# A change to a kernel

A Trainium2 kernel in Tile. Each change is traced through the code before it is run; then its result is given, and at the end why.

## The inputs

From the reference program:

~~~python
kernel_name = 'mk_conv_preact_d4_conv_nchw192_6d5073'
~~~

The reference program's inputs, by name, type and shape:

~~~text
x: float32 [2, 192, 96, 96]
L0_conv_w_reduce: float32 [180, 192]
L0_conv_b_reduce: float32 [180]
L0_conv_w_offset: float32 [360, 180]
L0_conv_b_offset: float32 [360]
L0_conv_w_dcnw: float32 [180, 180, 3, 3]
L0_conv_b_dcnw: float32 [180]
L0_conv_w_dcnh: float32 [180, 180, 3, 3]
L0_conv_b_dcnh: float32 [180]
L0_conv_w_expand: float32 [192, 180]
L0_conv_b_expand: float32 [192]
L0_conv_w_attn: float32 [2, 180]
L0_conv_b_attn: float32 [2]
L1_conv_merge_w: float32 [192, 192, 1, 1]
L1_conv_merge_b: float32 [192]
L2_conv_Wk: float32 [192, 192]
L2_conv_Wv: float32 [192, 192]
L2_conv_Wr: float32 [192, 192]
L2_conv_Wo: float32 [192, 192]
L2_conv_ln_g: float32 [192]
L2_conv_ln_b: float32 [192]
L2_conv_w_decay: float32 [192]
L2_conv_u: float32 [192]
L3_conv_W_in: float32 [768, 192]
L3_conv_conv_w: float32 [384, 1, 4]
L3_conv_conv_b: float32 [384]
L3_conv_W_x: float32 [44, 384]
L3_conv_W_dt: float32 [384, 12]
L3_conv_b_dt: float32 [384]
L3_conv_A_log: float32 [384, 16]
L3_conv_D: float32 [384]
L3_conv_W_out: float32 [192, 384]
~~~

## The kernel

This version passes the check below. Parts that the changes do not touch are left out, as marked.

~~~python
from contextlib import ExitStack
import concourse.bass as bass
from concourse import mybir
from concourse.masks import make_identity
F32 = mybir.dt.float32
I32 = mybir.dt.int32
AF = mybir.ActivationFunctionType
ALU = mybir.AluOpType
AX = mybir.AxisListType
PSUM = bass.MemoryType.PSUM
DRAM = bass.MemoryType.DRAM
B, C, H, W = 2, 192, 96, 96
HW = H * W
P = 128
CH = 96
CM, MH = 180, 90
G, CG, KK = 10, 18, 9
NS = 2 * G * KK
PITCH = 106
FRAME = 4
CW = 194
QW = 98
REACH = 3
PS = 5
WS = PS + 2 * REACH
WN = WS * WS
NPS = 20
PT = 5
LT = PT * PS * PS
SW = NPS * PS + 2
SR = PS + 2
N512 = HW // 512
KCH = -(-G * KK * CG // P)
EPS = 1e-5
DI, NST, DTR = 384, 16, 12
ND = DI // P
def rows_of(ap, n):
    return bass.AP(ap.tensor, ap.offset, [[0, n], [1, ap.size()]])
def halves(ap):
    return ap.rearrange("(k p) t -> p k t", k=2)
class Net:
    def __init__(self, tc, ctx, ins):
        self.tc, self.nc, self.ins = tc, tc.nc, ins
        nc = self.nc
        self.const = ctx.enter_context(tc.tile_pool(name="const", bufs=1))
        self.dram = ctx.enter_context(tc.tile_pool(name="dram", bufs=1, space=DRAM))
# ... lines 47 to 51 left out
    def load(self, name, shape, src=None, pool=None):
        t = (pool or self.const).tile(shape, F32, name=f"sb_{name}")
        self.nc.sync.dma_start(out=t, in_=self.ins[name] if src is None else src)
        return t
# ... lines 56 to 59 left out
    def gn(self, layer, b, stats):
# ... lines 61 to 63 left out
        with tc.tile_pool(name=f"gn{layer}{b}", bufs=1) as sm, tc.tile_pool(
            name=f"gnp{layer}{b}", bufs=1, space=PSUM
        ) as ps:
# ... lines 67 to 69 left out
            pm = ps.tile([CH, 2], F32, name="pm")
# ... lines 71 to 73 left out
            d = sm.tile([CH, 2], F32, name="d")
            nc.vector.tensor_tensor(d, mv[:, :, 0], mean, ALU.subtract)
            nc.vector.tensor_tensor(d, d, d, ALU.mult)
            nc.vector.tensor_tensor(d, d, mv[:, :, 1], ALU.add)
            pv = ps.tile([CH, 2], F32, name="pv")
            nc.tensor.matmul(pv, self.gmat, d, start=True, stop=True)
            sd = sm.tile([CH, 2], F32, name="sd")
            nc.scalar.activation(sd, pv, AF.Sqrt, bias=self.eps[:CH])
# ... lines 82 to 89 left out
    def stats_of(self, src, layer):
        nc, tc = self.nc, self.tc
        out = []
        with tc.tile_pool(name=f"st{layer}", bufs=3) as sb:
            for b in range(B):
                stats = self.new_stats(layer, b)
                for n in range(0, N512, 3):
                    xt = sb.tile([CH, 2, 3 * 512], F32, name="xt")
                    nc.sync.dma_start(
                        out=xt, in_=halves(src[b])[:, :, n * 512 : (n + 3) * 512]
# ... lines 100 to 104 left out
                            )
                out.append(stats)
        return out
    def layer0(self, x, out):
        nc, tc, ins = self.nc, self.tc, self.ins
        stats = self.stats_of(x, 0)
        new = [self.new_stats(1, b) for b in range(B)]
        with ExitStack() as ctx:
            wp = ctx.enter_context(tc.tile_pool(name="w0", bufs=1))
            xr_d, xp_d, f_d = [], [], []
            for b in range(B):
                xr_d.append(self.dram.tile([CM, HW], F32, name=f"xr_d{b}"))
                xp_d.append(self.dram.tile([PITCH, PITCH, CW], F32, name=f"xp_d{b}"))
                f_d.append(self.dram.tile([2, CM, HW], F32, name=f"f_d{b}"))
            with tc.tile_pool(name="wr0", bufs=1) as wr:
                wred = self.load_halves("w_red", CM, wr)
                bred = self.load("b_red", [MH, 2], pool=wr)
                bredbc = self.load("b_red_row", [CH, CM], rows_of(ins["b_red_row"], CH), wr)
                zero = wr.tile([PITCH, 6 * CW], F32, name="zero")
                nc.vector.memset(zero, 0.0)
                for b in range(B):
# ... lines 126 to 150 stand in the diff
    def reduce0(self, b, x, gn, wred, bred, bredbc, zero, xr_d, xp_d):
        nc, tc = self.nc, self.tc
        R = 4
        T = R * W
        F = FRAME
        end = PITCH - F - W
        with tc.tile_pool(name=f"r0{b}", bufs=3) as sb, tc.tile_pool(
            name=f"r0p{b}", bufs=2, space=PSUM
        ) as ps:
            for y in (*range(F), *range(F + H, PITCH)):
                nc.scalar.dma_start(out=xp_d[y], in_=zero[:, :CW])
            nc.scalar.dma_start(
                out=xp_d[F : F + H, :F, :].rearrange("y x c -> y (x c)"), in_=zero[:H, : F * CW]
            )
            nc.scalar.dma_start(
                out=xp_d[F : F + H, F + W :, :].rearrange("y x c -> y (x c)"),
                in_=zero[:H, : end * CW],
            )
            for r in range(0, H, R):
                xt = sb.tile([CH, 2, T], F32, name="xt")
                nc.sync.dma_start(out=xt, in_=halves(x[b])[:, :, r * W : r * W + T])
# ... lines 172 to 174 left out
                xr = sb.tile([MH, 2, T], F32, name="xr")
                for m in range(2):
                    pr = ps.tile([MH, T], F32, name="pr")
                    for k in range(2):
                        nc.tensor.matmul(
                            pr, wred[:, k, m * MH : (m + 1) * MH], xn[:, k], start=k == 0, stop=k == 1
                        )
                    nc.scalar.activation(xr[:, m], pr, AF.Identity, bias=bred[:, m : m + 1])
                nc.sync.dma_start(
                    out=xr_d.rearrange("(k p) t -> p k t", k=2)[:, :, r * W : r * W + T], in_=xr
                )
                xk = sb.tile([W, R, CW], F32, name="xk")
                nc.gpsimd.memset(xk[:, :, CM:], 0.0)
                for i in range(R):
                    pk = ps.tile([W, CM], F32, name="pk")
                    for k in range(2):
                        nc.tensor.matmul(
                            pk, xn[:, k, i * W : (i + 1) * W], wred[:, k], start=k == 0, stop=k == 1
                        )
                    nc.vector.tensor_tensor(xk[:, i, :CM], pk, bredbc, ALU.add)
                nc.scalar.dma_start(
                    out=xp_d[F + r : F + r + R, F : F + W, :].rearrange("y x c -> x y c"), in_=xk
                )
# ... lines 198 to 215 stand in the diff
                lane,
                pattern=[[0, 1]],
                base=0,
                channel_multiplier=1,
# ... lines 220 to 226 stand in the diff
                    nc.vector.tensor_scalar(ge, v, float(step * i), None, ALU.is_ge)
                    nc.vector.tensor_tensor(out, out, ge, ALU.add)
            patch = tmp.tile([P, 1], F32, name="patch")
            count(patch, lane, PS * PS, PT + 1, 0.0)
            rest = tmp.tile([P, 1], F32, name="rest")
            nc.vector.scalar_tensor_tensor(
                rest, patch, float(-PS * PS), lane, ALU.mult, ALU.add
            )
            row = tmp.tile([P, 1], F32, name="row")
            count(row, rest, PS, PS, 0.0)
            nc.vector.scalar_tensor_tensor(
                place[:, 1:2], row, float(-PS), rest, ALU.mult, ALU.add
# ... lines 239 to 245 stand in the diff
        wd = wn.tile([P, 2, KK, 2, CM], F32, name="wd")
        wl = wn.tile([P, KK, CM], F32, name="wl")
        nc.gpsimd.memset(wd, 0.0)
        nc.gpsimd.memset(wl, 0.0)
        for cv in range(2):
            src = ins["w_dcn"][cv].rearrange("(g t c) o -> g c t o", g=G, t=KK)
            for g in range(G):
                at = g % 4 * 32
                if g < 8:
                    dst = wd[at : at + CG, cv, :, g // 4, :]
                else:
                    at += cv * 64
# ... lines 258 to 280 stand in the diff
                nc.gpsimd.memset(xs[:, :, :, 2 + W :], 0.0)
                if r0:
                    nc.gpsimd.memset(xs[:, :, :r0, 2 : 2 + W], 0.0)
                if r0 + n < SR:
                    nc.gpsimd.memset(xs[:, :, r0 + n :, 2 : 2 + W], 0.0)
                for k in range(2):
                    nc.sync.dma_start(
                        out=xs[:, k, r0 : r0 + n, 2 : 2 + W],
                        in_=xr_d[k * MH : (k + 1) * MH, lo * W : hi * W].rearrange(
                            "p (y x) -> p y x", x=W
                        ),
                    )
                return xs
            def shifted(ap, t, c0, n):
                ky, kx = t // 3, t % 3
                return ap[..., 2 - ky : 2 - ky + PS, c0 + 2 - kx : c0 + 2 - kx + n * PS].rearrange(
                    "p i (a j) -> p a i j", j=PS
                )
            def offsets(xs):
                ot = s1.tile([P, 5, NPS * PS * PS], F32, name="ot")
                for h in range(5):
                    n = min(2, KK - 2 * h)
                    pt = pst.tile([P, NPS * PS * PS], F32, name="pt")
                    for k in range(2):
# ... lines 305 to 311 stand in the diff
                                tile_position=(0, e * 64),
# ... lines 313 to 331 stand in the diff
                        if e < 2
                        else po[:LT, lo : lo + 40].unsqueeze(1),
# ... lines 334 to 378 stand in the diff
                    for q in range(m):
                        nc.tensor.transpose(
                            pt[:WN, q], sp[:LT, q0 + q], self.ident[:LT, :LT]
# ... lines 382 to 509 stand in the diff
            wp = ctx.enter_context(tc.tile_pool(name=f"w0f{b}", bufs=1))
            sb = ctx.enter_context(tc.tile_pool(name=f"d0{b}", bufs=1))
            pso = ctx.enter_context(tc.tile_pool(name=f"d0o{b}", bufs=1, space=PSUM))
            pst = ctx.enter_context(tc.tile_pool(name=f"d0t{b}", bufs=2, space=PSUM))
            psf = ctx.enter_context(tc.tile_pool(name=f"d0f{b}", bufs=2, space=PSUM))
            quad_d = self.dram.tile([QW * QW * G, 4 * CG], F32, name=f"quad_d{b}")
            woff = self.load(
                "w_off", [MH, 2, 2 * NS], ins["w_off"].rearrange("(k p) o -> p k o", k=2), wp
            )
            base = self.load("b_off", [P, 2 * NS], rows_of(ins["b_off"], P), wp)
            taps = self.load("c_taps", [P, 2 * NS], rows_of(ins["c_taps"], P), wp)
            nc.vector.tensor_tensor(base, base, taps, ALU.add)
            groups = self.load("c_groups", [P, NS], rows_of(ins["c_groups"], P), wp)
            wd = wp.tile([P, 2, KCH, CM], F32, name="wd")
            full = (KCH - 1) * P
            for cv in range(2):
                src = ins["w_dcn"][cv]
                nc.sync.dma_start(
                    out=wd[:, cv, : KCH - 1, :],
                    in_=src[:full].rearrange("(i p) o -> p i o", p=P),
                )
# ... lines 531 to 536 stand in the diff
                q = sb.tile([QW, 4, G, CG], F32, name="q")
                for i in range(2):
                    nc.sync.dma_start(
                        out=q[:, 2 * i : 2 * i + 2].rearrange("x j g c -> x j (g c)"),
                        in_=bass.AP(
                            xp_d.tensor,
                            xp_d.offset + ((i + corner) * PITCH + corner) * CW + y * (PITCH * CW),
                            [[CW, QW], [CW, 2], [1, CM]],
                        ),
                    )
                t = sb.tile([QW, G, 4, CG], F32, name="t")
                nc.vector.tensor_copy(t, q.rearrange("x k g c -> x g k c"))
                nc.sync.dma_start(
                    out=quad_d[bass.ds(y * (QW * G), QW * G)].rearrange("(x g) c -> x (g c)", g=G),
                    in_=t.rearrange("x g k c -> x (g k c)"),
                )
            with tc.For_i(0, HW // P, 1) as ti:
                xr = sb.tile([MH, 2, P], F32, name="xr")
                nc.sync.dma_start(
                    out=xr,
                    in_=xr_d.rearrange("(k p) t -> p k t", k=2)[:, :, bass.ds(ti * P, P)],
                )
                place = sb.tile([P, 2, 1], F32, name="place")
                nc.sync.dma_start(out=place, in_=ins["c_place"][:, :, bass.ds(ti, 1)])
                po = pso.tile([P, 2, NS], F32, name="po")
                pof = po.rearrange("p a s -> p (a s)")
                for k in range(2):
                    nc.tensor.matmul(pof, xr[:, k], woff[:, k], start=k == 0, stop=k == 1)
                pos = sb.tile([P, 2 * NS], F32, name="pos")
                for a in range(2):
                    nc.vector.scalar_tensor_tensor(
                        pos[:, a * NS : (a + 1) * NS],
                        po[:, a],
                        place[:, a],
                        base[:, a * NS : (a + 1) * NS],
# ... lines 572 to 574 left out
                nc.vector.tensor_scalar(pos, pos, 0.0, float(W + 1), ALU.max, ALU.min)
                whole = sb.tile([P, 2 * NS], I32, name="whole")
                nc.vector.tensor_copy(whole, pos)
                lo = sb.tile([P, 2, NS], F32, name="lo")
                lof = lo.rearrange("p a s -> p (a s)")
                nc.vector.tensor_copy(lof, whole)
                over = sb.tile([P, 2 * NS], F32, name="over")
                nc.vector.tensor_tensor(over, lof, pos, ALU.is_gt)
                nc.vector.tensor_tensor(lof, lof, over, ALU.subtract)
                d = sb.tile([P, 2, 2, NS], F32, name="d")
                nc.vector.tensor_tensor(
                    d[:, :, 1], pos.rearrange("p (a s) -> p a s", a=2), lo, ALU.subtract
                )
                nc.vector.tensor_scalar(d[:, :, 0], d[:, :, 1], -1.0, 1.0, ALU.mult, ALU.add)
                wt = sb.tile([P, 2, 2, NS], F32, name="wt")
# ... lines 590 to 600 left out
                idx = sb.tile([P, NS], I32, name="idx")
                nc.vector.scalar_tensor_tensor(idx, row, float(G), groups, ALU.mult, ALU.add)
                for cv in range(2):
                    g = sb.tile([P, S, 4 * CG], F32, name="g")
# ... lines 605 to 613 left out
                    w4 = wt.rearrange("p i j s -> p s (i j)")[:, cv * S : (cv + 1) * S]
                    nc.vector.tensor_tensor(
                        g4, g4, w4.unsqueeze(3).to_broadcast([P, S, 4, CG]), ALU.mult
# ... lines 617 to 620 left out
                    val = sb.tile([P, S, CG], F32, name="val")
                    nc.vector.tensor_tensor(val, g4[:, :, 0], g4[:, :, 1], ALU.add)
                    vf = val.rearrange("p s c -> p (s c)")
                    vT = sb.tile([P, KCH, P], F32, name="vT")
                    size = [min(P, S * CG - i * P) for i in range(KCH)]
                    for i0 in range(0, KCH, 4):
                        pt = pst.tile([P, 4, P], F32, name="pt")
                        n = min(4, KCH - i0)
                        for i in range(n):
                            c = size[i0 + i]
                            nc.tensor.transpose(
                                pt[:c, i, :], vf[:, (i0 + i) * P : (i0 + i) * P + c], self.ident
                            )
                        c = size[i0]
                        nc.scalar.copy(vT[:c, i0 : i0 + n, :], pt[:c, :n, :])
                    pf = psf.tile([MH, 2, P], F32, name="pf")
                    for m in range(2):
                        for i in range(KCH):
                            nc.tensor.matmul(
                                pf[:, m],
                                wd[: size[i], cv, i, m * MH : (m + 1) * MH],
                                vT[: size[i], i, :],
                                start=i == 0,
                                stop=i == KCH - 1,
                            )
                    f = sb.tile([MH, 2, P], F32, name="f")
                    for m in range(2):
                        nc.scalar.activation(
                            f[:, m], pf[:, m], AF.Identity, bias=bd[:, cv, m : m + 1]
                        )
# ... lines 651 to 662 stand in the diff
        with tc.tile_pool(name=f"e0{b}", bufs=3) as sb, tc.tile_pool(
            name=f"e0s{b}", bufs=1
        ) as sm, tc.tile_pool(name=f"e0p{b}", bufs=4, space=PSUM) as ps, tc.tile_pool(
# ... lines 666 to 674 stand in the diff
            )
            pl = pa.tile([CH, 2], F32, name="pl")
            for k in range(2):
                nc.tensor.matmul(pl, avg96[:, k], wat[:, k], start=k == 0, stop=k == 1)
            lg = sm.tile([CH, 2], F32, name="lg")
            nc.vector.tensor_tensor(lg, pl, bat, ALU.add)
            top = sm.tile([CH, 1], F32, name="top")
            nc.vector.tensor_tensor(top, lg[:, 0:1], lg[:, 1:2], ALU.max)
            nc.vector.tensor_scalar(lg, lg, top, None, ALU.subtract)
            nc.scalar.activation(lg, lg, AF.Exp)
            nc.vector.tensor_tensor(top, lg[:, 0:1], lg[:, 1:2], ALU.add)
            nc.vector.reciprocal(top, top)
            at = sm.tile([CH, 2], F32, name="at")
            nc.vector.tensor_scalar(at, lg, top, None, ALU.mult)
            for n in range(HW // T):
                cols = slice(n * T, (n + 1) * T)
                ft = sb.tile([MH, 2, 2, T], F32, name="ft")
                for cv in range(2):
                    nc.sync.dma_start(
                        out=ft[:, cv],
                        in_=f_d[cv].rearrange("(k p) t -> p k t", k=2)[:, :, cols],
                    )
                xt = sb.tile([CH, 2, T], F32, name="xt")
                nc.sync.dma_start(out=xt, in_=halves(x[b])[:, :, cols])
                mix = sb.tile([MH, 2, T], F32, name="mix")
                nc.scalar.activation(mix, ft[:, 1], AF.Copy, scale=at[:MH, 0:1])
                nc.vector.scalar_tensor_tensor(
                    mix, ft[:, 0], at[:MH, 1:2], mix, ALU.mult, ALU.add
                )
                y = sb.tile([CH, 2, T], F32, name="y")
                for m in range(2):
# ... lines 706 to 714 left out
                    nc.vector.scalar_tensor_tensor(
                        y[:, m], pe, bex[:, m : m + 1], xt[:, m], ALU.add, ALU.add
                    )
                    nc.vector.bn_stats(new[:, m, n, :], y[:, m])
                nc.scalar.dma_start(out=halves(out[b])[:, :, cols], in_=y)
    def layer1(self, x, out, stats):
        nc, tc = self.nc, self.tc
        R = 16
        T = R * W
        new = [self.new_stats(2, b) for b in range(B)]
        gns = [self.gn(1, b, stats[b]) for b in range(B)]
        with tc.tile_pool(name="w1", bufs=1) as wp, tc.tile_pool(
            name="l1", bufs=2
        ) as sb, tc.tile_pool(name="l1p", bufs=4, space=PSUM) as ps:
            wm = self.load_halves("w_merge", C, wp)
            bm = self.load("b_merge", [CH, 2], pool=wp)
            for b in range(B):
                for r in range(0, H, R):
                    lo, hi = max(r - 1, 0), min(r + R + 1, H)
# ... lines 734 to 767 left out
                    for i in range(T // 512):
                        cols = slice(i * 512, (i + 1) * 512)
# ... lines 770 to 794 left out
    def layer2(self, x, out, stats):
# ... lines 796 to 800 left out
        with ExitStack() as ctx:
            wp = ctx.enter_context(tc.tile_pool(name="w2", bufs=1))
            sb = ctx.enter_context(tc.tile_pool(name="l2", bufs=2))
            s1 = ctx.enter_context(tc.tile_pool(name="l2s", bufs=1))
            ps = ctx.enter_context(tc.tile_pool(name="l2p", bufs=4, space=PSUM))
            pn = ctx.enter_context(tc.tile_pool(name="l2n", bufs=1, space=PSUM))
            po = ctx.enter_context(tc.tile_pool(name="l2o", bufs=2, space=PSUM))
# ... lines 808 to 814 left out
            ones = wp.tile([CH, CH], F32, name="ones")
# ... lines 816 to 829 left out
            def wkv(m, xn, back, last):
# ... lines 831 to 857 left out
                b2 = sb.tile([CH, T], F32, name="b2")
# ... lines 859 to 883 left out
            def load(b, c):
                xt = sb.tile([CH, 2, T], F32, name="xt")
                nc.sync.dma_start(out=xt, in_=halves(x[b])[:, :, c * T : (c + 1) * T])
                xn = sb.tile([CH, 2, T], F32, name="xn")
                for k in range(2):
                    self.normalize(xn[:, k], xt[:, k], gns[b], k)
                return xt, xn
            def forward(b):
                last = [None, None]
# ... lines 893 to 899 left out
            def backward(b):
                last = [None, None]
                for c in reversed(range(NC)):
# ... lines 903 to 923 left out
                    for i in range(T // 512):
                        cols = slice(i * 512, (i + 1) * 512)
                        pm = pn.tile([CH, 512], F32, name="pm")
# ... lines 927 to 934 left out
                        pv = pn.tile([CH, 512], F32, name="pv")
# ... lines 936 to 971 left out
    def layer3(self, x, out, stats):
        nc, tc, ins = self.nc, self.tc, self.ins
        T = 768
        NH = 2
        TN = T // NH
        NC = HW // T
        gns = [self.gn(3, b, stats[b]) for b in range(B)]
        with ExitStack() as ctx:
            wp = ctx.enter_context(tc.tile_pool(name="w3", bufs=1))
            sb = ctx.enter_context(tc.tile_pool(name="l3", bufs=2))
            s1 = ctx.enter_context(tc.tile_pool(name="l3s", bufs=1))
            sc = ctx.enter_context(tc.tile_pool(name="l3c", bufs=3))
            dr = ctx.enter_context(tc.tile_pool(name="l3d", bufs=2, space=DRAM))
            ps = ctx.enter_context(tc.tile_pool(name="l3p", bufs=2, space=PSUM))
# ... lines 986 to 993 left out
            b2 = self.load("b_dt", [P, ND], pool=wp)
# ... lines 995 to 1002 left out
            def prepare(b, c):
# ... lines 1004 to 1008 left out
                us = sb.tile([P, ND, T], F32, name="us")
# ... lines 1010 to 1012 left out
                for d in range(ND):
                    xi = s1.tile([P, T + 3], F32, name="xi")
                    nc.scalar.copy(xi[:, 0:3], tail[:, d])
                    for j in range(2 * NH):
                        z, i = divmod(j, NH)
                        cols = slice(i * TN, (i + 1) * TN)
                        pe = ps.tile([P, TN], F32, name="pe")
                        at = z * DI + d * P
# ... lines 1021 to 1037 left out
                for i in range(NH):
                    cols = slice(i * TN, (i + 1) * TN)
# ... lines 1040 to 1053 left out
                for d in range(ND):
                    e = s1.tile([P, T], F32, name="e")
                    for i in range(NH):
                        cols = slice(i * TN, (i + 1) * TN)
# ... lines 1058 to 1073 left out
            def scan(c, n, got, acc):
                _, us, _, bc, dl, du = got
# ... lines 1076 to 1098 left out
            def finish(b, c, got, acc):
                xt, us, zs = got[:3]
                y = s1.tile([P, ND, T], F32, name="y")
                for d in range(ND):
                    for i in range(NH):
                        cols = slice(i * TN, (i + 1) * TN)
# ... lines 1105 to 1113 left out
                for i in range(NH):
                    cols = slice(i * TN, (i + 1) * TN)
# ... lines 1116 to 1130 left out
            got = prepare(*steps[0])
            for s, (b, c) in enumerate(steps):
# ... lines 1133 to 1139 left out
                got = then
def network(tc, ins, out):
    with ExitStack() as ctx:
        net = Net(tc, ctx, ins)
        x = ins["x"]
        xs = [net.dram.tile([B, C, HW], F32, name=f"x{i}_d") for i in range(1, 4)]
# ... lines 1146 to 1155 left out
    off = (2, G, KK, 2)
    place = np.arange(HW).reshape(-1, P).T
    tap = np.arange(2 * G * KK) % KK
    got = {
        "x": a["x"].reshape(B, C, HW),
        "w_red": l0["w_reduce"].T,
        "b_red": col(l0["b_reduce"], MH),
        "b_red_row": l0["b_reduce"],
        "w_off": l0["w_offset"].reshape(*off, CM).transpose(4, 3, 0, 1, 2).reshape(CM, 2 * NS),
# ... lines 1165 to 1208 left out
    ins = {
        k[3:]: nc.dram_tensor(k, v.shape, mybir.dt.from_np(v.dtype), kind="ExternalInput").ap()
        for k, v in arrays.items()
    }
# ... lines 1213 to 1217 left out
~~~

## The check

Each version is built for the chip and then run in the instruction-level simulator with its race detector on. The run must end, and the outputs must be finite and agree with the reference within bounds. A version can fail by a data race, a semaphore race, a deadlock, NaN or inf, wrong values, a read of memory that it has not written, or a refusal by the build. The simulator fills memory that was never written with NaN and refuses most reads of bytes that still belong to an earlier tile. Tile gives a tile its slot at its first write; tiles of one tag take their slots in the order in which the code first writes them, while other ready work may be reordered; a deadlock over slots is found when the kernel is built.

## Change 1, to the kernel above

~~~diff
--- before.py
+++ after.py
@@ -126,25 +126,25 @@
                     self.reduce0(
                         b, x, self.gn(0, b, stats[b]), wred, bred, bredbc, zero, xr_d[b], xp_d[b]
                     )
-            bd = self.load("b_dcn", [MH, 2, 2], pool=wp)
             far = wp.tile([1, B], I32, name="far")
-            sums = [wp.tile([MH, 2, 2, NPS], F32, name=f"sums{b}") for b in range(B)]
+            sums = [self.dram.tile([2, CM], F32, name=f"sums_d{b}") for b in range(B)]
             with tc.tile_pool(name="wn0", bufs=1) as wn:
                 con = self.near_constants(wn)
                 for b in range(B):
-                    self.near0(b, xr_d[b], xp_d[b], f_d[b], sums[b], far, con, bd)
+                    self.near0(b, xr_d[b], xp_d[b], f_d[b], sums[b], far, con)
             for b in range(B):
                 rv = nc.values_load(far[0:1, b : b + 1], min_val=0, max_val=1)
                 with tc.If(rv > 0):
-                    self.far0(b, xr_d[b], xp_d[b], f_d[b], sums[b], bd)
+                    self.far0(b, xr_d[b], xp_d[b], f_d[b], sums[b])
+            we = ctx.enter_context(tc.tile_pool(name="we0", bufs=1))
             wex = self.load(
-                "w_exp", [MH, 2, C], ins["w_exp"].rearrange("(k p) o -> p k o", k=2), wp
+                "w_exp", [MH, 2, C], ins["w_exp"].rearrange("(k p) o -> p k o", k=2), we
             )
-            bex = self.load("b_exp", [CH, 2], pool=wp)
+            bex = self.load("b_exp", [CH, 2], pool=we)
             wat = self.load(
-                "w_attn", [MH, 2, 2], ins["w_attn"].rearrange("(k p) o -> p k o", k=2), wp
+                "w_attn", [MH, 2, 2], ins["w_attn"].rearrange("(k p) o -> p k o", k=2), we
             )
-            bat = self.load("b_attn", [CH, 2], rows_of(ins["b_attn"], CH), wp)
+            bat = self.load("b_attn", [CH, 2], rows_of(ins["b_attn"], CH), we)
             for b in range(B):
                 self.expand0(b, x, out, f_d[b], sums[b], wex, bex, wat, bat, new[b])
         return new
@@ -198,18 +198,24 @@
     def near_constants(self, wn):
         nc, tc, ins = self.nc, self.tc, self.ins
         con = {}
-        woff = wn.tile([MH, 2, KK, 64], F32, name="woff")
+        woff = wn.tile([MH, 2, KK * 4 * G + 24], F32, name="woff")
         nc.vector.memset(woff, 0.0)
         with tc.tile_pool(name="wo0", bufs=1) as tmp:
             raw = self.load(
                 "w_off", [MH, 2, 2 * NS], ins["w_off"].rearrange("(k p) o -> p k o", k=2), tmp
             )
             for k in range(2):
-                nc.vector.tensor_copy(
-                    woff[:, k, :, : 4 * G], raw[:, k].rearrange("p (s t) -> p t s", t=KK)
-                )
+                for a in range(2):
+                    for cv in range(2):
+                        nc.vector.tensor_copy(
+                            woff[:, k, : KK * 4 * G].rearrange(
+                                "p (t a g c) -> p a c t g", t=KK, a=2, c=2
+                            )[:, a, cv],
+                            raw[:, k].rearrange("p (a c g t) -> p a c t g", a=2, c=2, t=KK)[
+                                :, a, cv
+                            ],
+                        )
         con["woff"] = woff
-        con["base"] = self.load("b_off", [P, 2 * NS], rows_of(ins["b_off"], P), wn)
         with tc.tile_pool(name="pl0", bufs=1) as tmp:
             lane = tmp.tile([P, 1], F32, name="lane")
             nc.gpsimd.iota(
@@ -220,7 +226,7 @@
                 allow_small_or_imprecise_dtypes=True,
             )
             ge = tmp.tile([P, 1], F32, name="ge")
-            place = wn.tile([P, 2], F32, name="place")
+            place = tmp.tile([P, 2], F32, name="place")
             def count(out, v, step, n, start):
                 nc.vector.memset(out, start)
                 for i in range(1, n):
@@ -239,7 +245,22 @@
             )
             nc.vector.tensor_scalar(place[:, 1:2], place[:, 1:2], float(REACH), None, ALU.add)
             nc.vector.tensor_scalar(place[:, 0:1], row, float(REACH), None, ALU.add)
-        con["place"] = place
+            raw = self.load("b_off", [P, 2 * NS], rows_of(ins["b_off"], P), tmp)
+            base = wn.tile([P, 2, NS], F32, name="base")
+            for a in range(2):
+                for cv in range(2):
+                    nc.vector.tensor_scalar(
+                        base[:, a].rearrange("p (g c t) -> p g c t", c=2, t=KK)[:, :, cv],
+                        raw.rearrange("p (a c g t) -> p a c g t", a=2, c=2, t=KK)[:, a, cv],
+                        place[:, a : a + 1],
+                        None,
+                        ALU.add,
+                    )
+        con["base"] = base.rearrange("p a s -> p (a s)")
+        step = wn.tile([P, WS], F32, name="step")
+        for w in range(WS):
+            nc.vector.memset(step[:, w : w + 1], float(w))
+        con["step"] = step
         ones = wn.tile([P, 1], F32, name="ones")
         nc.vector.memset(ones, 1.0)
         con["ones"] = ones
@@ -258,23 +279,35 @@
                     dst = wl[at : at + CG]
                 nc.sync.dma_start(out=dst, in_=src[g])
         con["wd"], con["wl"] = wd, wl
+        b1 = wn.tile([P, 2], F32, name="b1")
+        b2 = wn.tile([P, 1], F32, name="b2")
+        nc.vector.memset(b2, 0.0)
+        rest = CM - P
+        for cv in range(2):
+            src = ins["b_dcn"][:, cv]
+            nc.sync.dma_start(out=b1[:MH, cv : cv + 1], in_=src[:, 0:1])
+            nc.sync.dma_start(out=b1[MH:, cv : cv + 1], in_=src[: P - MH, 1:2])
+            nc.sync.dma_start(out=b2[cv * 64 : cv * 64 + rest], in_=src[P - MH :, 1:2])
+        con["b1"], con["b2"] = b1, b2
         return con
-    def near0(self, b, xr_d, xp_d, f_d, sums, far, con, bd):
+    def near0(self, b, xr_d, xp_d, f_d, sums, far, con):
         nc, tc = self.nc, self.tc
         with ExitStack() as ctx:
             sb = ctx.enter_context(tc.tile_pool(name=f"n0{b}", bufs=2))
             s1 = ctx.enter_context(tc.tile_pool(name=f"n0s{b}", bufs=1))
-            s3 = ctx.enter_context(tc.tile_pool(name=f"n0t{b}", bufs=3))
-            sv = ctx.enter_context(tc.tile_pool(name=f"n0v{b}", bufs=6))
-            pso = ctx.enter_context(tc.tile_pool(name=f"n0o{b}", bufs=1, space=PSUM))
+            ss = ctx.enter_context(tc.tile_pool(name=f"n0t{b}", bufs=5))
             pst = ctx.enter_context(tc.tile_pool(name=f"n0q{b}", bufs=3, space=PSUM))
+            s3 = ctx.enter_context(tc.tile_pool(name=f"n0u{b}", bufs=3))
             psv = ctx.enter_context(tc.tile_pool(name=f"n0w{b}", bufs=2, space=PSUM))
             psf = ctx.enter_context(tc.tile_pool(name=f"n0f{b}", bufs=1, space=PSUM))
-            most = s1.tile([P, 2 * NS], F32, name="most")
+            rest = CM - P
+            tot1 = s1.tile([P, 2, NPS], F32, name="tot1")
+            tot2 = s1.tile([P, NPS], F32, name="tot2")
+            most = s1.tile([P, 2, 4 * 2 * KK], F32, name="most")
             nc.vector.memset(most, 0.0)
             edge = FRAME - 1 - REACH
             def strip(i):
-                xs = sb.tile([MH, 2, SR, SW], F32, name="xs")
+                xs = s1.tile([MH, 2, SR, SW], F32, name="xs")
                 lo, hi = max(PS * i - 2, 0), min(PS * i + PS, H)
                 r0, n = lo - (PS * i - 2), hi - lo
                 nc.gpsimd.memset(xs[:, :, :, 0:2], 0.0)
@@ -305,7 +338,7 @@
                         for e in range(n):
                             nc.tensor.matmul(
                                 pt[e * 64 : e * 64 + 64],
-                                con["woff"][:, k, 2 * h + e],
+                                con["woff"][:, k, (2 * h + e) * 4 * G : (2 * h + e) * 4 * G + 64],
                                 shifted(xs[:, k], 2 * h + e, 0, NPS),
                                 start=k == 0,
                                 stop=k == 1,
@@ -313,19 +346,19 @@
                             )
                     nc.scalar.copy(ot[: n * 64, h], pt[: n * 64])
                 return ot
-            def hats(ot, j):
-                po = pso.tile([P, 512], F32, name="po")
+            def positions(ot, j):
+                po = pst.tile([P, 512], F32, name="pt")
                 for h in range(5):
                     n = 104 if h < 4 else 40
                     nc.tensor.transpose(
                         po[:LT, h * 104 : h * 104 + n], ot[:n, h, j * LT : (j + 1) * LT], self.ident[:n, :n]
                     )
-                off = sb.tile([P, 2 * NS], F32, name="off")
+                u = s3.tile([P, 2, NS], F32, name="u")
                 for e in range(3):
                     tap = slice(e, 8, 2) if e < 2 else slice(8, 9)
                     lo, n = (e * 64, 4) if e < 2 else (416, 1)
                     nc.vector.tensor_tensor(
-                        off[:LT].rearrange("p (s t) -> p t s", t=KK)[:, tap],
+                        u[:LT].rearrange("p a (s t) -> p t (a s)", t=KK)[:, tap],
                         po[:LT, : n * 104].rearrange("p (h w) -> p h w", w=104)[
                             :, :, lo : lo + 40
                         ]
@@ -334,45 +367,46 @@
                         con["base"][:LT].rearrange("p (s t) -> p t s", t=KK)[:, tap],
                         ALU.add,
                     )
-                u = sb.tile([P, 2 * NS], F32, name="u")
+                return u
+            def hats(u, g0, ng):
+                n = ng * 2 * KK
+                h = sb.tile([P, 2, 4 * 2 * KK, WS], F32, name="h")
+                hs = h[:LT, :, :n]
+                at = slice(g0 * 2 * KK, g0 * 2 * KK + n)
                 for a in range(2):
-                    nc.vector.tensor_scalar(
-                        u[:LT, a * NS : (a + 1) * NS],
-                        off[:LT, a * NS : (a + 1) * NS],
-                        con["place"][:LT, a : a + 1],
-                        None,
-                        ALU.add,
-                    )
-                h = s1.tile([P, WS, 2, NS], F32, name="h")
-                hf = h.rearrange("p w a s -> p w (a s)")
-                for w in range(WS):
-                    nc.vector.tensor_scalar(hf[:LT, w], u[:LT], float(w), None, ALU.subtract)
-                nc.scalar.activation(hf[:LT], hf[:LT], AF.Abs)
-                nc.vector.tensor_tensor(most[:LT], most[:LT], hf[:LT, WS // 2], ALU.max)
-                nc.scalar.activation(
-                    hf[:LT], hf[:LT], AF.Relu, bias=con["ones"][:LT], scale=-1.0
-                )
+                    nc.vector.tensor_tensor(
+                        hs[:, a],
+                        u[:LT, a, at].unsqueeze(2).to_broadcast([LT, n, WS]),
+                        con["step"][:LT].unsqueeze(1).to_broadcast([LT, n, WS]),
+                        ALU.subtract,
+                    )
+                    nc.scalar.activation(hs[:, a], hs[:, a], AF.Abs)
+                nc.vector.tensor_tensor(
+                    most[:LT, :, :n], most[:LT, :, :n], hs[..., WS // 2], ALU.max
+                )
+                for a in range(2):
+                    nc.scalar.activation(
+                        hs[:, a], hs[:, a], AF.Relu, bias=con["ones"][:LT], scale=-1.0
+                    )
                 return h
             def windows(i, j):
-                xw = sb.tile([P, PT, CW], F32, name="xw")
-                for a in range(PT):
+                xw = sb.tile([P, 2 * PT, CW], F32, name="xw")
+                for a in range(2 * PT):
                     y, x = PS * i + edge, PS * (j * PT + a) + edge
-                    nc.sync.dma_start(
-                        out=xw[:WN, a],
-                        in_=xp_d[y : y + WS, x : x + WS],
-                    )
+                    nc.sync.dma_start(out=xw[:WN, a], in_=xp_d[y : y + WS, x : x + WS])
                 return xw
-            def weigh(h, s0, n):
-                sp = s3.tile([P, 18, WN], F32, name="sp")
-                hy = h[:LT, :, 0, s0 : s0 + n].rearrange("p w s -> p s w")
-                hx = h[:LT, :, 1, s0 : s0 + n].rearrange("p w s -> p s w")
+            def weigh(h, g):
+                n = 2 * KK
+                sp = sb.tile([P, n, WN], F32, name="sp")
+                hy = h[:LT, 0, g * n : (g + 1) * n]
+                hx = h[:LT, 1, g * n : (g + 1) * n]
                 nc.vector.tensor_tensor(
-                    sp[:LT, :n].rearrange("p s (y x) -> p s y x", x=WS),
+                    sp[:LT].rearrange("p s (y x) -> p s y x", x=WS),
                     hy.unsqueeze(3).to_broadcast([LT, n, WS, WS]),
                     hx.unsqueeze(2).to_broadcast([LT, n, WS, WS]),
                     ALU.mult,
                 )
-                st = s3.tile([P, 18, LT], F32, name="st")
+                st = ss.tile([P, n, LT], F32, name="st")
                 for q0 in range(0, n, 4):
                     m = min(4, n - q0)
                     pt = pst.tile([P, 4, LT], F32, name="pt")
@@ -382,128 +416,122 @@
                         )
                     nc.scalar.copy(st[:WN, q0 : q0 + m], pt[:WN, :m])
                 return st
-            def sample(xw, sts, gs):
-                val = sv.tile([P, KK, PT, PS * PS], F32, name="val")
-                for a0 in range(0, PT, 2):
-                    m = min(2, PT - a0)
-                    pv = psv.tile([P, 2, 256], F32, name="pv")
-                    for a in range(m):
+            def sample(val, u, xw, j, g0):
+                ng = min(4, G - g0)
+                h = hats(u, g0, ng)
+                sts = [weigh(h, g) for g in range(ng)]
+                a = 0
+                while a < PT:
+                    m = 1 if len(sts) == 4 else min(2, PT - a)
+                    n = 2 * KK if len(sts) == 4 else KK
+                    w = n * PS * PS
+                    pv = psv.tile([P, 512], F32, name="pv")
+                    for e in range(m):
                         for q in range(4):
-                            st, at = sts[q]
+                            st = sts[q % len(sts)]
+                            g = g0 + q % len(sts)
+                            s0 = 0 if len(sts) == 4 else q // 2 * KK
+                            at = (a + e) * PS * PS
                             nc.tensor.matmul(
-                                pv[q * 32 : q * 32 + 32, a, : KK * PS * PS],
-                                xw[:WN, a0 + a, gs[q] * CG : gs[q] * CG + 32],
-                                st[
-                                    :WN,
-                                    at : at + KK,
-                                    (a0 + a) * PS * PS : (a0 + a + 1) * PS * PS,
-                                ],
+                                pv[q * 32 : q * 32 + 32, e * w : (e + 1) * w],
+                                xw[:WN, j * PT + a + e, g * CG : g * CG + 32],
+                                st[:WN, s0 : s0 + n, at : at + PS * PS],
                                 start=True,
                                 stop=True,
                                 tile_position=(0, q * 32),
                             )
+                    c0 = (j * PT + a) * PS * PS
                     nc.vector.tensor_copy(
-                        val[:, :, a0 : a0 + m].rearrange("p t a l -> p a t l"),
-                        pv[:, :m, : KK * PS * PS].rearrange("p a (t l) -> p a t l", t=KK),
-                    )
-                return val
-            def convolve(vals, last, fa, j):
-                pfs = []
-                for cv in range(2):
-                    pfs.append(psf.tile([P, 2, SR, PT * PS + 2], F32, name=f"pf{cv}"))
-                for cv in range(2):
-                    for m in range(2):
-                        for i in range(2):
-                            for t in range(KK):
-                                nc.tensor.matmul(
-                                    shifted(pfs[cv][:MH, m], t, 0, PT),
-                                    con["wd"][:, cv, t, i, m * MH : (m + 1) * MH],
-                                    vals[cv][i][:, t].rearrange("p a l -> p (a l)"),
-                                    start=m == 0 and i == 0 and t == 0,
-                                    stop=False,
-                                    skip_group_check=True,
-                                )
+                        val[:, :n, c0 : c0 + m * PS * PS].rearrange(
+                            "p s (e l) -> p e s l", e=m
+                        ),
+                        pv[:, : m * w].rearrange("p (e s l) -> p e s l", e=m, s=n),
+                    )
+                    a += m
+            def convolve(pfs, i, val):
+                first = i == 0
                 for m in range(2):
+                    cols = slice(0, P) if m == 0 else slice(P, CM)
                     for t in range(KK):
                         for cv in range(2):
-                            at = slice(cv * 64, cv * 64 + 64)
+                            to = pfs[cv] if m == 0 else pfs[2][cv * 64 : cv * 64 + rest]
+                            at = slice(cv * 64, cv * 64 + 64) if i == 2 else slice(0, P)
+                            wt = con["wl"][at, t] if i == 2 else con["wd"][:, cv, t, i]
                             nc.tensor.matmul(
-                                shifted(pfs[cv][:MH, m], t, 0, PT),
-                                con["wl"][at, t, m * MH : (m + 1) * MH],
-                                last[at, t].rearrange("p a l -> p (a l)"),
-                                start=False,
-                                stop=t == KK - 1,
+                                shifted(to, t, 0, 2 * PT),
+                                wt[:, cols],
+                                val[at, t if i == 2 else cv * KK + t],
+                                start=first and t == 0,
+                                stop=i == 2 and t == KK - 1,
                                 skip_group_check=True,
-                                tile_position=(cv * 64, 0),
+                                tile_position=(at.start, m * cv * 64),
                             )
-                c0 = j * PT * PS
-                for cv in range(2):
-                    to = fa[:, cv, :, :, c0 : c0 + PT * PS + 2]
-                    nc.vector.tensor_tensor(to, to, pfs[cv][:MH], ALU.add)
             def done(i, fa):
                 lo, hi = max(PS * i - 2, 0), min(PS * i + 3, H)
                 r0, n = lo - (PS * i - 2), hi - lo
-                f = s1.tile([MH, 2, 2, PS * W], F32, name="f")
-                for cv in range(2):
-                    for m in range(2):
-                        nc.scalar.activation(
-                            f[:, cv, m, : n * W].rearrange("p (y x) -> p y x", x=W),
-                            fa[:, cv, m, r0 : r0 + n, 2 : 2 + W],
-                            AF.Identity,
-                            bias=bd[:, cv, m : m + 1],
-                        )
-                nc.vector.tensor_reduce(
-                    sums[:, :, :, i].rearrange("p m c -> p c m"), f[:, :, :, : n * W], AX.X, ALU.add
-                )
+                f = s1.tile([P, 3, PS * W], F32, name="f")
+                for c in range(3):
+                    nc.scalar.activation(
+                        f[:, c, : n * W].rearrange("p (y x) -> p y x", x=W),
+                        fa[:, c, r0 : r0 + n, 2 : 2 + W],
+                        AF.Identity,
+                        bias=con["b1"][:, c : c + 1] if c < 2 else con["b2"],
+                    )
+                nc.vector.tensor_reduce(tot1[:, :, i], f[:, :2, : n * W], AX.X, ALU.add)
+                nc.vector.tensor_reduce(tot2[:, i : i + 1], f[:, 2, : n * W], AX.X, ALU.add)
                 for cv in range(2):
                     nc.scalar.dma_start(
-                        out=f_d[cv].rearrange("(k p) t -> p k t", k=2)[:, :, lo * W : hi * W],
-                        in_=f[:, cv, :, : n * W],
-                    )
-            fb = None
+                        out=f_d[cv, :P, lo * W : hi * W], in_=f[:, cv, : n * W]
+                    )
+                    nc.scalar.dma_start(
+                        out=f_d[cv, P:, lo * W : hi * W],
+                        in_=f[cv * 64 : cv * 64 + rest, 2, : n * W],
+                    )
+            fa = s1.tile([P, 3, SR, SW], F32, name="fa")
+            keep = SR - PS
+            nc.gpsimd.memset(fa, 0.0)
             for i in range(NPS):
                 ot = offsets(strip(i))
-                fa = sb.tile([MH, 2, 2, SR, SW], F32, name="fa")
-                keep = SR - PS
-                if fb is None:
-                    nc.gpsimd.memset(fa, 0.0)
-                else:
-                    nc.gpsimd.memset(fa[:, :, :, keep:], 0.0)
+                if i:
+                    nc.gpsimd.tensor_copy(fa[:, :, :keep], fa[:, :, PS:])
+                    nc.gpsimd.memset(fa[:, :, keep:], 0.0)
+                for j in range(0, NPS // PT, 2):
+                    xw = windows(i, j)
+                    us = [positions(ot, j + e) for e in range(2)]
+                    wide = 2 * PT * PS + 2
+                    pfs = [psf.tile([P, SR, wide], F32, name=f"pf{c}") for c in range(3)]
+                    for l in range(3):
+                        val = sb.tile([P, 2 * KK, 2 * LT], F32, name="val")
+                        for e in range(2):
+                            sample(val, us[e], xw, e, 4 * l)
+                        convolve(pfs, l, val)
+                    c0 = j * PT * PS
+                    for c in range(2):
+                        to = fa[:, c, :, c0 : c0 + wide]
+                        nc.vector.tensor_tensor(to, to, pfs[c], ALU.add)
                     for cv in range(2):
-                        nc.gpsimd.tensor_copy(fa[:, cv, :, :keep], fb[:, cv, :, PS:])
-                fb = fa
-                for j in range(NPS // PT):
-                    xw = windows(i, j)
-                    h = hats(ot, j)
-                    sts = {}
-                    for cv in range(2):
-                        for g in range(0, G, 2):
-                            sts[cv, g] = None
-                    def lots(keys):
-                        got = []
-                        for cv, g in keys:
-                            st = weigh(h, cv * G * KK + g * KK, 2 * KK)
-                            got += [(st, 0), (st, KK)]
-                        return got
-                    vals = []
-                    for cv in range(2):
-                        vals.append(
-                            [
-                                sample(xw, lots([(cv, g), (cv, g + 2)]), list(range(g, g + 4)))
-                                for g in (0, 4)
-                            ]
-                        )
-                    last = sample(xw, lots([(0, 8), (1, 8)]), [8, 9, 8, 9])
-                    convolve(vals, last, fa, j)
+                        at = slice(cv * 64, cv * 64 + rest)
+                        to = fa[at, 2, :, c0 : c0 + wide]
+                        nc.vector.tensor_tensor(to, to, pfs[2][at], ALU.add)
                 done(i, fa)
+            for c in range(2):
+                t1 = s1.tile([P, 1], F32, name="t1")
+                nc.vector.tensor_reduce(t1, tot1[:, c], AX.X, ALU.add)
+                nc.sync.dma_start(out=sums[c, :P].unsqueeze(1), in_=t1)
+            t2 = s1.tile([P, 1], F32, name="t2")
+            nc.vector.tensor_reduce(t2, tot2, AX.X, ALU.add)
+            for cv in range(2):
+                nc.sync.dma_start(
+                    out=sums[cv, P:].unsqueeze(1), in_=t2[cv * 64 : cv * 64 + rest]
+                )
             m1 = s1.tile([P, 1], F32, name="m1")
-            nc.vector.tensor_reduce(m1, most, AX.X, ALU.max)
-            pm = pso.tile([1, P], F32, name="po")
+            nc.vector.tensor_reduce(m1, most.rearrange("p a s -> p (a s)"), AX.X, ALU.max)
+            pm = pst.tile([1, P], F32, name="pt")
             nc.tensor.transpose(pm, m1, self.ident)
             m2 = s1.tile([1, 1], F32, name="m2")
             nc.vector.tensor_reduce(m2, pm, AX.X, ALU.max)
             nc.vector.tensor_scalar(far[:, b : b + 1], m2, float(WS // 2), None, ALU.is_gt)
-    def far0(self, b, xr_d, xp_d, f_d, sums, bd):
+    def far0(self, b, xr_d, xp_d, f_d, sums_d):
         nc, tc, ins = self.nc, self.tc, self.ins
         S = G * KK
         with ExitStack() as ctx:
@@ -531,6 +559,8 @@
                 nc.sync.dma_start(
                     out=wd[: G * KK * CG - full, cv, KCH - 1, :], in_=src[full:]
                 )
+            bd = self.load("b_dcn", [MH, 2, 2], pool=wp)
+            sums = wp.tile([MH, 2, 2], F32, name="sums")
             nc.vector.memset(sums, 0.0)
             corner = FRAME - 1
             with tc.For_i(0, QW, 1) as y:
@@ -651,12 +681,16 @@
                     part = sb.tile([MH, 2, 1], F32, name="part")
                     nc.vector.tensor_reduce(part, f, AX.X, ALU.add)
                     nc.vector.tensor_tensor(
-                        sums[:, :, cv, 0:1], sums[:, :, cv, 0:1], part, ALU.add
+                        sums[:, :, cv : cv + 1], sums[:, :, cv : cv + 1], part, ALU.add
                     )
                     nc.sync.dma_start(
                         out=f_d[cv].rearrange("(k p) t -> p k t", k=2)[:, :, bass.ds(ti * P, P)],
                         in_=f,
                     )
+            for cv in range(2):
+                nc.sync.dma_start(
+                    out=sums_d[cv].rearrange("(k p) -> p k", k=2), in_=sums[:, :, cv]
+                )
     def expand0(self, b, x, out, f_d, sums, wex, bex, wat, bat, new):
         nc, tc = self.nc, self.tc
         T = 512
@@ -666,9 +700,12 @@
             name=f"e0q{b}", bufs=1, space=PSUM
         ) as pa:
             avg = sm.tile([MH, 2], F32, name="avg")
-            nc.vector.tensor_reduce(
-                avg, sums.rearrange("p m c t -> p m (c t)"), AX.X, ALU.add
-            )
+            total = sm.tile([MH, 2, 2], F32, name="total")
+            for cv in range(2):
+                nc.sync.dma_start(
+                    out=total[:, :, cv], in_=sums[cv].rearrange("(k p) -> p k", k=2)
+                )
+            nc.vector.tensor_reduce(avg, total, AX.X, ALU.add)
             avg96 = sm.tile([MH, 2, CH], F32, name="avg96")
             nc.vector.tensor_scalar(
                 avg96, avg.unsqueeze(2).to_broadcast([MH, 2, CH]), 1.0 / HW, None, ALU.mult
~~~

### Trace

1. The diff in order.
 - layer0: `bd` leaves `wp`; `sums` becomes DRAM `sums_d{b}` [2,180]; the expand weights move to a later pool `we0`.
 - near_constants: `woff` is packed to [90,2,384]; `base` becomes [P,2,180] with the patch place folded in; `step`, `b1`, `b2` are new.
 - near0 pools: `st` gets 5 buffers, `u` 3, PSUM tags are `pt`x3, `pv`x2, `pf0..2`x1; `xs` and `fa` are single.
 - positions, hats, weigh and sample are re-indexed by group, and two patch rows share one `val` [P,18,250].
 - convolve splits output channels 128+52, with `pf2` shared by both cv halves.
 - done, the carry of `fa`, the totals, far0 and expand0 follow the new layouts.

2. PSUM space. `pt` is at most 512 fp32, one bank, times 3. `pv` is one bank times 2. `pf0..2` hold 7*52=364 fp32, one bank each. That is 8 banks of 8, and the final `pm` reuses tag `pt`. It fits exactly.

3. SBUF in near0, bytes per partition. h 2*6336, xw 2*7760, sp 2*8712, val 2*18000, st 5*9000, u 3*1440, xs 5712, ot 10000, f 5760, fa 8568, totals and `most` 816: 161792. `wn`: woff 3072, base 1440, step 44, wd 25920, wl 6480: 36956. The sum is 198748 against about 212992. The const pool (stats, identity, gmat) lies partly in omitted lines; if there are eight stats tiles of about 864 bytes, it is near 8 KB. The total cannot be completed, but nothing printed overruns it.

4. Offset columns. The input stores (a c g t). The copy places them at (t a g c), 40 per tap. The last stationary slice is `320:384`, inside 384 columns that were zeroed. Each 64-column slice but the last also carries 24 columns of the next tap, so PSUM rows 40..63 hold extra values. Does positions read them? The transposes take 104 rows, but the reads are `lo : lo + 40` with lo=0, 64 or 416. The extra rows are dropped. Destination `(a s)` of `u` merges since 180=20*9, and s=(g c) agrees with both `woff` and `base`. Tap slices 0,2,4,6 / 1,3,5,7 / 8 write all of `u[:LT]` before hats reads it.

5. hats. For g0=0, n=72: `u[..., 0:72]` minus `step` gives [125,72,11]. For g0=8, ng=2 and n=36, at=144..180. `most` was zeroed and is maximised on `hs[..., 5]` after Abs and before Relu, through the same tile, so Tile orders it. All eleven `step` columns are set.

6. Windows. With j=2 and a=9, x=95, ending at 106=PITCH. Sample reads `xw[:WN, e*5 + a]`, 0..9, all written. Channel slice for g=9 is 162..194, the padded frame width.

7. sample by hand. With four groups: m=1, n=18, w=450 of 512, quadrant q takes group g0+q, matching `wd` rows `g % 4 * 32` and block g//4. With two groups: a=0 and 2 give m=2, a=4 gives m=1, w=225. Quadrants 0..3 are (8,cv0), (9,cv0), (8,cv1), (9,cv1), agreeing with `at += cv * 64`. The evacuation writes columns `c0 : c0 + m * 25`, together 0..249 over both e. For l=2 planes 9..17 of `val` stay unwritten; convolve reads only `val[at, t]`, t<9. No unwritten byte is read.

8. Does a `start=True` on a second matmul in `pv` lose the first? The Trainium skill's PSUM page says the flag clears bits, not data, and nothing accumulates there. The data survives.

9. convolve flags. For m=0 the first tap starts `pf0` and `pf1` over 128 partitions, all four quadrants. For m=1 the two starts cover partitions 0..51 and 64..115 of `pf2`, quadrants 0-1 and 2-3. The second start clears none of the first's bits. Later taps overwrite where the bit is clear and add elsewhere; the nine shifted 5x50 patches cover all 7x52 cells. Column reach is 2+50=52. The later pieces l=1 and l=2 never start again. Sums are whole.

10. Suspicion: at l=2, m=1, cv0 runs at tile (0,0) and cv1 at (64,64), both K=64 and both into the `pf2` bank. Could they collide? The Trainium skill's PSUM page quotes the vendor that different row tiles may not use one bank at once, but also that different column tiles may, on disjoint partitions; the measured collision is in one bank and one quadrant. Here the quadrants are 0-1 and 2-3, and `cv * 64` fixes that. A bank-wide check in the simulator would object; the measured rule does not. This stays the main residual risk.

11. Slots. Four `st` are live in one sample, with five buffers. Two `u` are live out of three. `h` is done once its weigh calls are. Each `pf` is first written in convolve and freed by the adds into `fa`. `ot` and `xs` with one buffer merely serialise strips. Every first write on a tag follows code order, and no holder needs a later tile of its own tag beyond the count. No cycle appears.

12. `fa`. It is zeroed whole once. For i>0 rows 5,6 are copied to 0,1 (no overlap), then rows 2..6 zeroed; both are tracked against done's reads. In block 2, partitions 52..63 and 116..127 stay zero, and `b2` is zeroed there, so the full-height activation and totals are finite. Strip 0: n=3, r0=2; strip 19: lo=93, n=3; middle n=5, filling 480.

13. Biases. Channel 128 is half 1, p=38: `src[: P - MH, 1:2]` gives 38 rows to `b1[90:]`, and `src[38:]` gives 52 rows to `b2`. Correct.

14. Totals. `t1` goes to `sums[c, :128]`, and `t2` slices to the last 52. far0 writes the same DRAM tile inside its If, with its own zeroed `sums` and freshly loaded `bd`. expand0 reads [90,2] per cv with half as k, and reduces over cv. The DMAs of far0 and expand0 have a strided last dimension; the skill's DMA page describes that as one descriptor per element, likely slow here rather than refused. DRAM tiles are tracked like `f_d`.

15. Weighing. Layouts, coverage, slots and PSUM capacity agree. The riskiest new access is the pair of diagonal row tiles writing `pf2` in step 10, closed by `pfs[2][cv * 64 : cv * 64 + rest]` keeping their quadrants apart; SBUF room is the second risk. The forecast is a pass.

Verdict before the run: it passes the check (chance of passing: 70 in 100).

### Result

The version passed the check. It also gave the right result on a Trainium2 chip.

## Why change 1 passed

A near version read memory that it had not written, or went out of bounds:

~~~text
RuntimeError: Attempt to read data for sbuf tensor b2_2026 (id: 249) accessed memory that's potentially conflicting with
  - xk_1833 (line 186, 
~~~

From that version to this one:

~~~diff
--- before.py
+++ after.py
@@ -282,4 +282,5 @@
         b1 = wn.tile([P, 2], F32, name="b1")
         b2 = wn.tile([P, 1], F32, name="b2")
+        nc.vector.memset(b2, 0.0)
         rest = CM - P
         for cv in range(2):
~~~

The weak place is the bias of block 2. `b2` has 128 partitions, but its two DMAs write only `cv * 64 : cv * 64 + rest` with `rest` 52, that is 0..51 and 64..115. In `done` the activation on `fa[:, c, ...]` takes `con["b2"]` as bias over all 128 partitions, so it also reads 52..63 and 116..127. `nc.vector.memset(b2, 0.0)` writes those 24 partitions first; Tile orders the DMAs after it.

The near version differs by that line alone. Its message names a read of `b2_2026` that meets `xk_1833`, a tile of `reduce0` whose bytes the slot of `b2` likely reuses: of the unwritten partitions, 52..63 lie within the 96 of `xk`. The rule, that most reads of bytes still held by an earlier tile are refused, is the checker's, shown for this read by the message. By the code, `f_d` and `sums` take only the 52 rows per half, so the stray values would be dropped; the near version on a chip: not run.

The trace in hindsight. The forecast was right. Step 12 decided it: "`b2` is zeroed there, so the full-height activation and totals are finite"; step 13 counts the 52 rows that leave the gaps. Step 15 nevertheless ranked `pf2` above this read. Step 4 is false in "The transposes take 104 rows": that holds for four, the fifth takes 40 by `n = 104 if h < 4 else 40`; its conclusion stands, since only 40 are read. Step 1 is loose in "two patch rows": the two groups of five patches that share `val` lie side by side in one strip, since `windows` takes one `y` for all ten. The result settles step 10's doubt: the two row tiles writing `pf2` in separate quadrants passed the checker and gave the right result on the chip. It also settles the SBUF room of step 3, whose const-pool figure rested on left-out lines and a guess of eight stats tiles.

To carry over. When a change packs pieces into partition blocks with gaps and then runs one instruction over all 128 partitions, list for every operand, the per-partition bias included, which partitions its writers cover, and look for the write that fills the gaps.
